# A change to a kernel

A Trainium2 kernel in raw Bass. Each change is traced through the code before it is run; then its result is given, and at the end why.

## The inputs

From the reference program:

~~~python
kernel_name = 'mk_adj_resnorm_d2_adj_r2_546a28'
_drawn_inputs = setup_inputs
def setup_inputs(seed: int=0):
    np.random.seed(seed)
    _w = jnp.asarray
    def _rec_inputs():
        import jax
        import jax.numpy as jnp
        _gk = jax.random.key(seed)
        x = -0.0004776 + 1.001 * jax.random.normal(jax.random.fold_in(_gk, 1), (1354, 512), jnp.float32)
        _a = jax.random.bernoulli(jax.random.fold_in(_gk, 2), 0.00295421, (1354, 1354))
        _a = jnp.logical_or(_a, jnp.eye(1354, dtype=bool))
        _af = _a.astype(jnp.float32)
        adj = _af
        return (x, adj)
    x, adj = _rec_inputs()
    def _L0_gnn_setup():
        import jax, jax.numpy as jnp
        import numpy as np
        N, H, E, HEADS = (1500, 512, 10000, 8)
        DK = H // HEADS
        key = jax.random.key(seed)
        k1, k2, k3, k4 = jax.random.split(key, 4)
        inst_feature = jax.random.normal(k1, (N, H), dtype=jnp.float32)
        rel_pair_index = jax.random.randint(k2, (E, 2), 0, N, dtype=jnp.int64)
        agg = jnp.zeros((N, N), dtype=jnp.float32)
        agg = agg.at[rel_pair_index[:, 0], rel_pair_index[:, 1]].set(1.0)
        agg = agg.at[jnp.arange(N), jnp.arange(N)].set(1.0)
        std = float(np.sqrt(2.0 / (H + DK)))
        Wq = jax.random.normal(k3, (H, H), dtype=jnp.float32) * std
        Wk = jax.random.normal(k4, (H, H), dtype=jnp.float32) * std
        bq = jnp.zeros((H,), dtype=jnp.float32)
        bk = jnp.zeros((H,), dtype=jnp.float32)
        return {'inst_feature': inst_feature, 'aggregator_matrix': agg, 'rel_pair_index': rel_pair_index, 'Wq': Wq, 'bq': bq, 'Wk': Wk, 'bk': bk}
    _L0_gnn_all = _L0_gnn_setup()
    _L0_gnn_in = {k: v for k, v in _L0_gnn_all.items() if k in ('rel_pair_index', 'Wq', 'bq', 'Wk', 'bk')}
    del _L0_gnn_all
    def _L1_gnn_setup():
        import jax, jax.numpy as jnp
        import numpy as np
        N = 4096
        IN_FEATURES = 512
        OUT_FEATURES = 512
        key = jax.random.key(seed)
        k_x, k_adj, k_w, k_b = jax.random.split(key, 4)
        x = jax.random.normal(k_x, (N, IN_FEATURES), dtype=jnp.float32)
        adj = jax.random.uniform(k_adj, (N, N), dtype=jnp.float32)
        stdv = 1.0 / np.sqrt(OUT_FEATURES)
        weight = jax.random.uniform(k_w, (IN_FEATURES, OUT_FEATURES), dtype=jnp.float32, minval=-stdv, maxval=stdv)
        bias = jax.random.uniform(k_b, (OUT_FEATURES,), dtype=jnp.float32, minval=-stdv, maxval=stdv)
        return {'x': x, 'adj': adj, 'weight': weight, 'bias': bias}
    _L1_gnn_all = _L1_gnn_setup()
    _L1_gnn_in = {k: v for k, v in _L1_gnn_all.items() if k in ('weight', 'bias')}
    del _L1_gnn_all
    return {'x': x, 'adj': adj, 'L0_gnn_rel_pair_index': _L0_gnn_in['rel_pair_index'], 'L0_gnn_Wq': _L0_gnn_in['Wq'], 'L0_gnn_bq': _L0_gnn_in['bq'], 'L0_gnn_Wk': _L0_gnn_in['Wk'], 'L0_gnn_bk': _L0_gnn_in['bk'], 'L1_gnn_weight': _L1_gnn_in['weight'], 'L1_gnn_bias': _L1_gnn_in['bias']}
def setup_inputs(seed=0):
    import zlib
    import numpy as np
    out = dict(_drawn_inputs(seed))
    spreads = {'L0_gnn_bq': (0.0, 2.0), 'L0_gnn_bk': (0.0, 2.0)}
    factors = {'L0_gnn_Wq': 40.394, 'L0_gnn_Wk': 46.139, 'L1_gnn_bias': 3.95}
    for name, (base, spread) in spreads.items():
        noise = np.random.default_rng([zlib.crc32(name.encode()), seed]).standard_normal(out[name].shape)
        drawn = base * np.exp(spread * noise) if base else spread * noise
        out[name] = jnp.asarray(drawn.astype(out[name].dtype))
    for name, factor in factors.items():
        out[name] = (out[name] * factor).astype(out[name].dtype)
    return out
~~~

## The kernel

This version passes the check below. Parts that the changes do not touch are left out, as marked.

~~~python
import numpy as np
import concourse.bass as bass
from concourse import mybir
from contextlib import ExitStack
N = 1354
H = 512
E = 10000
HEADS = 8
DK = H // HEADS
P = 128
T = (N + P - 1) // P
LAST = N - (T - 1) * P
NP = T * P
KF = H // P
EP = P
EC = -(-E // EP)
SLOTS = 64
TOP = 8
# ... lines 19 to 27 left out
CASTS_AFTER = {0: (4,), 1: (5,), 2: (6,), 3: (7, 8), 4: (9,), 5: (10,)}
LOOKS_IN = {8: (0, 1, 2, 3), 9: (4, 5, 6, 7)}
LOOK_AT = (0, 3, 6, 9)
# ... lines 31 to 36 stand in the diff
LAST_PARTS = ((0, 320), (320, H))
OUTS = 6
EARLY = 2
RING = 3
YS = 4
GW = H + 2
XS = 64.0
WS = 256.0
# ... lines 45 to 49 left out
FAR = 4096.0
GONE = -1e30
def resnorm_graph(nc, x, adj, pairs, pairs_left, b_qk, w1, b1, adj_t, adj_cols, wq_t, wk_t, adj_diag, out):
    f32, f16, bf16, i32 = mybir.dt.float32, mybir.dt.float16, mybir.dt.bfloat16, mybir.dt.int32
    i16, u8 = mybir.dt.int16, mybir.dt.uint8
    ALU, ACT, AX = mybir.AluOpType, mybir.ActivationFunctionType, mybir.AxisListType
    width = [P] * (T - 1) + [LAST]
    with ExitStack() as ctx:
        def sb(name, shape, dt=f32):
            return ctx.enter_context(nc.sbuf_tensor(name, shape, dt))
        def sem(name):
            return ctx.enter_context(nc.semaphore(name))
# ... lines 62 to 67 stand in the diff
        x_sb = sb("x_sb", [P, T, H])
        xs = sb("xs", [P, 2, T, H], f16)
        x1s = sb("x1s", [P, 2, T, H], f16)
        adjT = sb("adjT", [P, T, NP], f16)
# ... lines 72 to 78 stand in the diff
        whl = sb("whl", [P, 2, KF, H], f16)
        bias_col = sb("bias_col", [P, 2, KF])
        bias_q = sb("bias_q", [P, KF])
        xd = sb("xd", [P, 2, H])
        y = sb("y", [P, 2, H])
# ... lines 84 to 87 left out
        onehot = sb("onehot", [P, P * TOP], f16)
        stackL = sb("stackL", [P, NP], f16)
        bit_eye = sb("bit_eye", [P, T, WP + 1], f16)
        fold_eye = sb("fold_eye", [P, WP], f16)
# ... lines 92 to 98 stand in the diff
        below16 = sb("below16", [P, P], f16)
        slot_of = sb("slot_of", [P, P], f16)
        slot_no = sb("slot_no", [P, P, TOP], f16)
        earlier = sb("earlier", [P, SLOTS])
        col_no = sb("col_no", [P, NP], f16)
# ... lines 104 to 106 left out
        ed_i = sb("ed_i", [P, EC, 2], i32)
# ... lines 108 to 144 left out
        total = sb("total", [P, 1])
# ... lines 146 to 148 left out
        slot = sb("slot", [P, 16])
        slot_i = sb("slot_i", [P, 2], i32)
        count_i = sb("count_i", [P, 1], i32)
        raw = wraw[:, :]
        at = 0
# ... lines 154 to 159 left out
        subs16 = spread.bitcast(f16)
        spread_bf = spread.bitcast(bf16).rearrange("p (a h g) -> p a h g", a=2, h=HEADS)
        vsame16 = vsame.bitcast(f16)[:, 0:P]
        head_of = take(2)
        gsub, q, kk, dx1 = map(take, (GW, H, H, H))
        xsT, xoT, kT_slots = (take(KF * SLOTS) for _ in range(3))
        xsT, xoT = (a.bitcast(f16).rearrange("p (a n) -> p a n", a=2) for a in (xsT, xoT))
        qk = take(KF * P).rearrange("p (k two g) -> p k two g", k=KF, two=2)
        score = take(HEADS * EXTRA).rearrange("p (h g) -> p h g", h=HEADS)
# ... lines 169 to 175 stand in the diff
        d_prob, d_share = flat_stage[:, 0:N], flat_stage[:, N:2 * N]
        d_shareT = flat_stage[:, 2 * N:2 * N + NP].rearrange("p (k i) -> p k i", k=T)
        d_xT, d_qT = y[:, 0, :], y[:, 1, :]
        d_x1, d_y = xd[:, 0, :], xd[:, 1, :]
        x32 = xs[:, :, :, :].rearrange("p a t h -> p (a t h)").bitcast(f32).rearrange("p (t h) -> p t h", t=T)
        kT = x1s[:, :, :, :].rearrange("p a t h -> p (a t h)").bitcast(f32).rearrange("p (k i) -> p k i", k=KF)
# ... lines 182 to 184 left out
        tr = [ctx.enter_context(nc.psum_tensor(f"tr{i}", [P, 512], f32)) for i in range(3)]
# ... lines 186 to 188 left out
        edges_loaded, left_loaded, w1_loaded, wq_loaded, wk_loaded, bias_loaded = map(sem, ("edges_loaded", "left_loaded", "w1_loaded", "wq_loaded", "wk_loaded", "bias_loaded"))
        x_loaded = [sem(f"x_loaded{i}") for i in range(4)]
        adj_loaded = [sem(f"adj_loaded{i}") for i in range(RING)]
        diag_loaded, counts_stored, idx_ready, edges_looked_up = map(sem, ("diag_loaded", "counts_stored", "idx_ready", "edges_looked_up"))
        row_stored, col_stored, row_spread, col_spread = map(sem, ("row_stored", "col_stored", "row_spread", "col_spread"))
        y_stored = [sem(f"y_stored{i}") for i in range(YS)]
        pad_zeroed, consts, slot_consts, late_consts, bit_eye_ready = map(sem, ("pad_zeroed", "consts", "slot_consts", "late_consts", "bit_eye_ready"))
        dve_step, pool_step, edges_split = map(sem, ("dve_step", "pool_step", "edges_split"))
        x_hi, x_lo, w1_hi, w1_lo = map(sem, ("x_hi", "x_lo", "w1_hi", "w1_lo"))
        first_cast, adj_cast, words_done, words_folded, table_ready = map(sem, ("first_cast", "adj_cast", "words_done", "words_folded", "table_ready"))
        first_loaded = [sem(f"first_loaded{i}") for i in range(len(FIRST_PARTS))]
        hot_ready, looked, picked, selected = map(sem, ("hot_ready", "looked", "picked", "selected"))
        sums_done, coefs_ready = map(sem, ("sums_done", "coefs_ready"))
        y_ready, stats_ready, x1_ready, x1_hi, x1_lo = map(sem, ("y_ready", "stats_ready", "x1_ready", "x1_hi", "x1_lo"))
        mix_done, mix_hi, mix_lo, keys_ready, dots_done = map(sem, ("mix_done", "mix_hi", "mix_lo", "keys_ready", "dots_done"))
        moments_ready, root_ready, slot_moments, slot_root = map(sem, ("moments_ready", "root_ready", "slot_moments", "slot_root"))
        top_ready, top_found, flags_ready, numbered, many_ready, many_counted, onehot_ready, compacted = map(sem, ("top_ready", "top_found", "flags_ready", "numbered", "many_ready", "many_counted", "onehot_ready", "compacted"))
        count_ready = sem("count_ready")
        slot_idx_ready, xsub_in, xobj_in, gsub_in = map(sem, ("slot_idx_ready", "xsub_in", "xobj_in", "gsub_in"))
        spread_ready, subs_spread, same_ready = map(sem, ("spread_ready", "subs_spread", "same_ready"))
# ... lines 209 to 217 stand in the diff
        general_in, rows_in, general_step, early_read = map(sem, ("general_in", "rows_in", "general_step", "early_read"))
        turn = sem("turn")
        out_stored = [sem(f"out_stored{i}") for i in range(4)]
        last_stored = [sem(f"last_stored{i}") for i in range(2)]
        block = ctx.enter_context(nc.Block())
        def rows(ap2d, t):
            return ap2d[t * P:t * P + width[t], :]
        KEYS = 1
        KEY_TURNS = 5
        ROWS = KEYS + T * KEY_TURNS
        HEAD_TURNS = 4
        TAIL = 5 + HEADS * HEAD_TURNS
        ROW_TURNS = TAIL + 9
        HALVES = ROWS + T * ROW_TURNS
        MIX = HALVES + 1
        MIX_TURNS = 2
        FINISHED = MIX + KF * MIX_TURNS
# ... lines 235 to 241 stand in the diff
            for t in range(T):
                sp.dma_start(x32[0:width[t], t, :], rows(x, t)).then_inc(general_in, 16)
            sp.wait_ge(map_clear, 1)
            for t in range(T):
                sp.dma_start(rows(live_map, t), d_adj[0:width[t]]).then_inc(map_zeroed, 16)
            sp.wait_ge(map_marked, 16 * EC)
            for t in range(T):
                sp.wait_ge(turn, ROWS + t * ROW_TURNS)
                sp.dma_start(d_adj[0:width[t]], rows(adj, t)).then_inc(rows_in, 16)
                sp.dma_start(d_live[0:width[t]], rows(live_map, t)).then_inc(rows_in, 16)
            sp.wait_ge(turn, FINISHED)
        def general_pool(pool):
            pool.wait_ge(map_idx_ready, 1)
            pool.wait_ge(map_zeroed, 16 * T)
            for c in range(EC):
                nc.gpsimd.indirect_dma_start(
                    out=live_flat, out_offset=bass.IndirectOffsetOnAxis(ap=ed_idx[0:EP, c:c + 1], axis=0),
                    in_=ones[0:EP, 0:1], in_offset=None, bounds_check=N * N - 1, oob_is_err=False).then_inc(map_marked, 16)
                pool.wait_ge(map_marked, 16 * (c + 1))
            pool.wait_ge(turn, FINISHED)
        def general_pe(pe):
            mm = nc.tensor.matmul
            with pe.Fori(0, T) as t:
                at = KEYS + t * KEY_TURNS
                pe.wait_ge(turn, at + 1)
# ... lines 267 to 275 left out
            with pe.Fori(0, T) as t:
                at = ROWS + t * ROW_TURNS
# ... lines 278 to 312 left out
        def general_act(act):
            A = nc.scalar
            with act.Fori(0, T) as t:
                at = KEYS + t * KEY_TURNS
# ... lines 317 to 322 left out
            with act.Fori(0, T) as t:
                at = ROWS + t * ROW_TURNS
                act.wait_ge(turn, at + 2)
                A.copy(d_xT, tr[0][:, :]).then_inc(turn, 1)
                act.wait_ge(turn, at + 4)
# ... lines 328 to 330 left out
                for h in range(HEADS):
                    act.wait_ge(turn, at + 5 + HEAD_TURNS * h + 2)
                    A.activation(d_prob, d_score, ACT.Exp, bias=d_s[:, 4:5], accum_out=d_s[:, 7:8])
                    A.activation(d_s[:, 8:10], d_s[:, 5:7], ACT.Exp).then_inc(turn, 1)
                act.wait_ge(turn, at + TAIL + 2)
# ... lines 336 to 339 left out
                act.wait_ge(turn, at + TAIL + 5)
                A.activation(d_st[:, 10:11], d_st[:, 7:8], ACT.Sqrt, bias=eps[:]).then_inc(turn, 1)
                act.wait_ge(turn, at + TAIL + 7)
                A.activation(d_x1, d_y, ACT.Identity, bias=d_st[:, 9:10], scale=d_st[:, 8:9]).then_inc(turn, 1)
            act.wait_ge(turn, FINISHED)
        def general_dve(dve):
# ... lines 346 to 349 left out
            def step(ins):
                nonlocal k
                k += 1
                ins.then_inc(general_step, 1)
                dve.wait_ge(general_step, base + k)
# ... lines 355 to 360 stand in the diff
            V.memset(d_adj, 0.0).then_inc(map_clear, 1)
            V.memset(d_live, 0.0).then_inc(turn, 1)
            dve.wait_ge(general_in, 16 * T)
            done = k
            with dve.Fori(0, T) as t:
                at = KEYS + t * KEY_TURNS
                dve.wait_ge(turn, at)
                V.tensor_copy(d_x, x32[:, bass.ds(t, 1), :].rearrange("p o h -> p (o h)")).then_inc(turn, 1)
            s = d_s
            with dve.Fori(0, T) as t:
                base = done + t * ROW_STEPS
                k = 0
                at = ROWS + t * ROW_TURNS
                dve.wait_ge(turn, at)
# ... lines 375 to 385 left out
                for h in range(HEADS):
# ... lines 387 to 401 left out
                    if h == 0:
                        ins = V.tensor_scalar(d_share, d_prob, s[:, 14:15], None, ALU.mult)
                    else:
                        ins = V.scalar_tensor_tensor(d_share, d_prob, s[:, 14:15], d_share, ALU.mult, ALU.add)
# ... lines 406 to 429 left out
            V.memset(mix[:, :, :, N:NP], 0.0).then_inc(turn, 1)
            with dve.Fori(0, KF) as f:
                base = done + T * (ROW_STEPS + 2) + f * 3
                k = 0
                at = MIX + f * MIX_TURNS
                dve.wait_ge(turn, at + 1)
                for b, (i, j) in enumerate(SPANS):
                    high = mix[:, 0, bass.ds(f, 1), i:j].rearrange("p o i -> p (o i)")
                    low = mix[:, 1, bass.ds(f, 1), i:j].rearrange("p o i -> p (o i)")
# ... lines 439 to 444 left out
        def last_bank(half):
            return (out_bank(T - 1), tr[0])[half]
        def sum_bank(i):
            return (acc[0], acc[1], tr[2])[i % 3]
        def mix_bank(u):
# ... lines 450 to 455 stand in the diff
        def _(sp):
            sp.dma_start(ed_i[:], pairs.rearrange("(p c) two -> p c two", p=EP)).then_inc(edges_loaded, 16)
            for g, (a, b) in enumerate(FIRST_PARTS):
                sp.dma_start(stage[:, 0:2, a * P:b * P],
                             adj_t[0:2].rearrange("t p c -> p t c")[:, :, a * P:b * P]).then_inc(first_loaded[g], 16)
                if g < 3:
                    sp.dma_start(x_sb[:, a:b, :], x[a * P:b * P, :].rearrange("(t p) h -> p t h", p=P)).then_inc(x_loaded[g], 16)
            sp.dma_start(x_sb[:, T - 2, :], rows(x, T - 2)).then_inc(x_loaded[3], 16)
            sp.dma_start(x_sb[0:64, T - 1, :], x[(T - 1) * P:(T - 1) * P + 64, :]).then_inc(x_loaded[3], 16)
            sp.wait_ge(pad_zeroed, 1)
            sp.dma_start(x_sb[64:LAST, T - 1, :], x[(T - 1) * P + 64:N, :]).then_inc(x_loaded[3], 16)
            def load_adj(t):
                if t >= RING + 2:
                    sp.wait_ge(adj_cast, t - RING - 1)
# ... lines 470 to 488 left out
            sp.dma_start(bias_col[:, :, :], b_qk).then_inc(bias_loaded, 16)
            sp.wait_ge(adj_cast, T - 2)
# ... lines 491 to 498 stand in the diff
                sp.wait_ge(z_normed, n + 1)
                sp.dma_start(rows(out, t), y4(n)[0:width[t]]).then_inc(out_stored[n % 4], 16)
            sp.wait_ge(z_normed, T)
            sp.wait_ge(z_half_normed, 1)
            sp.dma_start(rows(out, OUT_ORDER[-1])[0:64, :], y4(T - 1)[0:64, :]).then_inc(last_stored[0], 16)
            for b in range(4):
                sp.wait_ge(out_stored[b], 16 * len(range(b, T - 1, 4)))
            for half in range(2):
                sp.wait_ge(last_stored[half], 16)
        @block.gpsimd
        def _(pool):
            nc.gpsimd.memset(x_sb[64:P, T - 1, :], 0.0).then_inc(pad_zeroed, 1)
# ... lines 511 to 513 left out
            nc.gpsimd.memset(ones[:], 1.0).then_inc(pool_step, 1)
# ... lines 515 to 530 left out
            nc.gpsimd.memset(earlier[:], 1.0).then_inc(late_consts, 1)
            for half in range(2):
                pool.wait_ge(late_consts, 1 + half)
                part = earlier[64 * half:64 * half + 64, :]
                nc.gpsimd.affine_select(out=part, in_=part, compare_op=ALU.is_gt, fill=0.0,
                                        base=0, pattern=[[-1, SLOTS]], channel_multiplier=1).then_inc(late_consts, 1)
            pool.wait_ge(late_consts, 3)
            nc.gpsimd.iota(col_no[:], pattern=[[1, NP]], base=0, channel_multiplier=0,
                           allow_small_or_imprecise_dtypes=True).then_inc(late_consts, 1)
            pool.wait_ge(idx_ready, 1)
            for c in range(LOOKED):
# ... lines 542 to 547 stand in the diff
                    out=found[0:EP, c:c + 1], out_offset=None, in_=adj_flat,
                    in_offset=bass.IndirectOffsetOnAxis(ap=top_i[0:EP, 3, c:c + 1], axis=0)).then_inc(top_found, 16)
            pool.wait_ge(slot_idx_ready, 1)
            nc.gpsimd.indirect_dma_start(
                out=xobj, out_offset=None, in_=x,
                in_offset=bass.IndirectOffsetOnAxis(ap=slot_i[:, 1:2], axis=0)).then_inc(xobj_in, 16)
            nc.gpsimd.indirect_dma_start(
                out=xsub, out_offset=None, in_=x,
                in_offset=bass.IndirectOffsetOnAxis(ap=slot_i[:, 0:1], axis=0)).then_inc(xsub_in, 16)
# ... lines 557 to 559 left out
            nc.gpsimd.indirect_dma_start(
                out=gsub, out_offset=None, in_=sums_dram,
                in_offset=bass.IndirectOffsetOnAxis(ap=slot_i[:, 0:1], axis=0)).then_inc(gsub_in, 16)
# ... lines 563 to 574 stand in the diff
        def _(act):
            def cast_adj(t):
                act.wait_ge(adj_loaded[t % RING], 16 * (t // RING + (t % RING == 2)))
                nc.scalar.copy(adjT[:, :, t * P:(t + 1) * P],
                               stage[:, t % RING, :].rearrange("p (k i) -> p k i", k=T)).then_inc(adj_cast, 1)
            def cast_first(g):
                a, b = FIRST_PARTS[g]
                act.wait_ge(first_loaded[g], 16)
                nc.scalar.copy(adjT[:, a:b, 0:2 * P].rearrange("p k (t i) -> p t k i", t=2),
# ... lines 584 to 586 left out
            def high_x(g):
                act.wait_ge(x_loaded[g], 16 if g < 3 else 48)
                for t in range(*FIRST_PARTS[g]):
                    nc.scalar.mul(xs[:, 0, t, :], x_sb[:, t, :], XS).then_inc(x_hi, 1)
# ... lines 591 to 595 left out
            for k in range(T):
                nc.scalar.mul(bit_eye[:, k, 0:WP], fold_eye[:], WORD_ONE * 2 ** k).then_inc(bit_eye_ready, 1)
# ... lines 598 to 602 left out
            for i in range(T):
# ... lines 604 to 606 left out
                act.dma_start(sums_dram[i * P:(i + 1) * P, 0:H], y4(i)).then_inc(y_stored[i % YS], 16)
                for t in CASTS_AFTER.get(i, ()):
                    cast_adj(t)
                if i == T - 1:
                    act.dma_start(sums_dram.rearrange("(t p) c -> p t c", p=P)[:, :, H:GW], counts[:, :, :]).then_inc(counts_stored, 16)
                if i == T - 2:
                    act.wait_ge(picked, LOOKS)
                    act.wait_ge(wq_loaded, 16)
                    nc.scalar.mul(wqk_hi[0], wT[:, 0], WQS).then_inc(wqk_hi_ready, 1)
                act.wait_ge(stats_ready, i + 1)
                nc.scalar.activation(x_sb[:, i, :], y4(i), ACT.Identity, bias=st[:, i % 2, 9:10],
                                     scale=st[:, i % 2, 8:9]).then_inc(x1_ready, 1)
                act.wait_ge(x1_ready, i + 1)
                nc.scalar.mul(x1s[:, 0, i, :], x_sb[:, i, :], XS).then_inc(x1_hi, 1)
            def mix_high(u):
                i, j = SPANS[u // KF]
                act.wait_ge(mix_done, u + 1)
                nc.scalar.mul(mix[:, 0, u % KF, i:j], mix_bank(u)[:, 0:j - i], 1.0 / XS).then_inc(mix_hi, 1)
# ... lines 625 to 627 left out
            nc.scalar.mul(wqk_hi[1], wT[:, 1], WQS).then_inc(wqk_hi_ready, 1)
            act.wait_ge(bias_row_loaded, 16)
            nc.scalar.mul(bias_hl[:, 0], bias_row[:, :], WS).then_inc(bias_split, 1)
            for u in range(3):
                mix_high(u)
# ... lines 633 to 639 stand in the diff
            nc.scalar.mul(xoT[:, 0], tr[2][:, 0:KF * SLOTS], XS).then_inc(xoT_hi, 1)
            act.wait_ge(xsub_T, 1)
            nc.scalar.mul(xsT[:, 0], tr[1][:, 0:KF * SLOTS], XS).then_inc(xsT_hi, 1)
            nc.scalar.mul(xo16[:, 0], xobj, XS).then_inc(xo_hi, 1)
            act.wait_ge(k_done, 1)
            act.wait_ge(bias_loaded, 16)
            for k in range(KF):
                last = nc.scalar.activation(kT_slots[:, k * SLOTS:(k + 1) * SLOTS], tr[2][:, k * SLOTS:(k + 1) * SLOTS],
                                            ACT.Identity, bias=bias_col[:, 1, k:k + 1], scale=1.0 / (XS * WQS))
# ... lines 649 to 658 left out
            mix_high(7)
            act.wait_ge(slot_moments, 2)
            root(st[:, 1], eps[:]).then_inc(slot_root, 1)
# ... lines 662 to 672 stand in the diff
                general_act(act)
            for t in range(T):
                act.wait_ge(z_moments, t + 1)
                root(st[:, t % 2], eps[:]).then_inc(z_root, 1)
                act.wait_ge(z_stats, t + 1)
                part = y4(t) if t < T - 1 else y4(t)[:, 0:HALF]
                nc.scalar.activation(part, part, ACT.Identity, bias=st[:, t % 2, 9:10],
                                     scale=st[:, t % 2, 8:9]).then_inc(z_normed, 1)
            act.wait_ge(z_normed, T)
            act.wait_ge(z_half_normed, 1)
            act.dma_start(rows(out, OUT_ORDER[-1])[64:P, :], y4(T - 1)[64:P, :]).then_inc(last_stored[1], 16)
        @block.vector
        def _(dve):
            steps = 0
            def step(ins):
                nonlocal steps
                steps += 1
                ins.then_inc(dve_step, 1)
                dve.wait_ge(dve_step, steps)
# ... lines 692 to 728 left out
            def fold(i):
                bank, new = tr[i % 2], fold_in[:, i % 2, :]
# ... lines 731 to 756 left out
            def pick(n):
                dve.wait_ge(looked, n + 1)
                dve.wait_ge(col_spread, 16)
                part, bank = edge_slice(n), tr[n % 2]
# ... lines 761 to 767 left out
            fits = slot[:, 8:9]
# ... lines 769 to 899 left out
            V.tensor_tensor(onehot[0:EP].rearrange("p (f c) -> p f c", f=P), pos16[0:EP].unsqueeze(1).broadcast_to([EP, P, TOP]),
                            slot_no[0:EP], ALU.is_equal).then_inc(onehot_ready, 1)
            many_candidates()
            dve.wait_ge(compacted, 1)
            step(V.tensor_copy(slot[:, 0:3], acc[3][:, CMP:CMP + 3]))
            V.tensor_copy(slot_i[:], slot[:, 0:2]).then_inc(slot_idx_ready, 1)
            sub, col, valid = slot[:, 3:4], slot[:, 1:2], slot[:, 2:3]
            step(V.tensor_scalar(slot[:, 5:6], valid, -1.0, FAR, ALU.add, ALU.mult))
            step(V.tensor_tensor(sub, slot[:, 0:1], slot[:, 5:6], ALU.add))
            eye = ident[0:64, 0:64]
            step(V.tensor_scalar(subs16[0:64, 0:64], eye, sub[0:64], None, ALU.mult))
            step(V.tensor_scalar(subs16[0:64, 64:128], eye, sub[0:64], None, ALU.mult))
            V.tensor_scalar(subs16[0:64, 128:192], eye, col[0:64], None, ALU.mult).then_inc(spread_ready, 1)
# ... lines 913 to 924 stand in the diff
            dve.wait_ge(same_ready, 1)
            dup_row, dup_key, rep, keep = small[:, 0:1], small[:, 1:2], small[:, 2:3], small[:, 3:4]
            junk = small[:, 16:80]
            step(V.tensor_tensor_reduce(out=junk, in0=same[:, 0:SLOTS], in1=earlier[:], scale=1.0, scalar=0.0,
                                        op0=ALU.mult, op1=ALU.max, accum_out=dup_row))
            step(V.tensor_tensor_reduce(out=junk, in0=keq, in1=earlier[:], scale=1.0, scalar=0.0,
                                        op0=ALU.mult, op1=ALU.max, accum_out=dup_key))
# ... lines 932 to 940 stand in the diff
            V.scalar_tensor_tensor(xsT[:, 1], tr[1][:, 0:KF * SLOTS], XS, xsT[:, 0], ALU.mult, ALU.subtract).then_inc(xsT_ready, 1)
            dve.wait_ge(w1_hi, 1)
            V.scalar_tensor_tensor(whl[:, 1], w1_raw, WS, whl[:, 0], ALU.mult, ALU.subtract).then_inc(w1_lo, 1)
            dve.wait_ge(xo_hi, 1)
# ... lines 945 to 951 stand in the diff
                                              kT_slots[:, k * SLOTS:(k + 1) * SLOTS].unsqueeze(1).broadcast_to([P, 2, SLOTS]),
                                              ALU.add, ALU.mult)
# ... lines 954 to 956 left out
            gone = slot[:, 6:7]
# ... lines 958 to 961 left out
            high, middle, low = (score_part[:, n] for n in range(3))
# ... lines 963 to 966 left out
            V.tensor_tensor(low[0:64], rest[0:64], middle[0:64], ALU.subtract).then_inc(dve_step, 1)
# ... lines 968 to 970 left out
            V.tensor_tensor(spread_bf[:, 0], eye_bf[:, :].unsqueeze(1).broadcast_to([P, HEADS, SLOTS]),
                            high.unsqueeze(2).broadcast_to([P, HEADS, SLOTS]), ALU.mult).then_inc(scores_ready, 1)
            V.tensor_tensor(spread_bf[0:64, 1], eye_bf[0:64].unsqueeze(1).broadcast_to([64, HEADS, SLOTS]),
                            low[0:64].unsqueeze(2).broadcast_to([64, HEADS, SLOTS]), ALU.mult).then_inc(scores_ready, 1)
# ... lines 975 to 1000 left out
            norm_a, norm_b = st[:, 0], st[:, 1]
# ... lines 1002 to 1017 left out
            V.scalar_tensor_tensor(vsame16[64:P], same[64:P], vv[64:P], vsame16[64:P], ALU.mult, ALU.subtract).then_inc(shares_ready, 1)
# ... lines 1019 to 1024 left out
            step(V.scalar_tensor_tensor(q, gsub[:, 0:H], n[:, 2:3], q, ALU.mult, ALU.add))
            mix_low(6)
            dve.wait_ge(mixed, 1)
            step(V.scalar_tensor_tensor(q, tr[2][:, :], 1.0 / (XS * VS), q, ALU.mult, ALU.add))
            moments(norm_b, q).then_inc(slot_moments, 1)
            mix_low(7)
            dve.wait_ge(slot_root, 1)
            step(scale_shift(norm_a))
# ... lines 1033 to 1050 stand in the diff
                general_dve(dve)
            def finish_stats(t):
                dve.wait_ge(z_root, t + 1)
# ... lines 1054 to 1059 stand in the diff
                dve.wait_ge(z_ready, t + 1)
                if t >= 2:
                    dve.wait_ge(z_normed, t - 1)
# ... lines 1063 to 1067 left out
            for n, (a, b) in enumerate(LAST_PARTS):
                part = y4(t)[:, a:b]
                dve.wait_ge(out_done, T + n)
# ... lines 1071 to 1073 left out
                ins = V.bn_stats(last_st[:, 6 * n:6 * n + 6], part)
                if n == 0:
                    ins.then_inc(dve_step, 1)
# ... lines 1077 to 1083 left out
            part = y4(t)[:, HALF:H]
            V.tensor_scalar(part, part, st[:, t % 2, 8:9], st[:, t % 2, 9:10], ALU.mult, ALU.add).then_inc(z_half_normed, 1)
        @block.tensor
        def _(pe):
            mm = nc.tensor.matmul
# ... lines 1089 to 1107 left out
            def look(n):
                part = edge_slice(n)
# ... lines 1110 to 1151 left out
            def mix_rows(first, last):
                for u, k in MIX_ORDER[first:last]:
                    i, j = SPANS[u // KF]
                    f = u % KF
                    if k == 0 and 2 <= u < 4:
                        pe.wait_ge(y_ready, T - 3 + u)
                    elif k == 0 and u >= 4:
# ... lines 1159 to 1169 stand in the diff
            mm(acc[3][:, TOT:TOT + TOP], ones16[0:EP, :], flag[0:EP, :], start=True, stop=True).then_inc(numbered, 1)
            mix_rows(31, 37)
            pe.wait_ge(onehot_ready, 1)
            for c in range(TOP):
                last = mm(acc[3][:, CMP:CMP + 3], onehot[0:EP, c:P * TOP:TOP], top3[0:EP, c, :], start=(c == 0), stop=(c == TOP - 1))
            last.then_inc(compacted, 1)
            pe.wait_ge(many_ready, 1)
            mm(tr[1][:, 0:1], ones16[0:EP, :], many16[0:EP, :], start=True, stop=True).then_inc(many_counted, 1)
            mix_rows(37, 42)
            pe.wait_ge(spread_ready, 1)
            mm(tr[0][:, 0:192], ones16[0:64, :], subs16[0:64, 0:192], start=True, stop=True).then_inc(subs_spread, 1)
# ... lines 1181 to 1213 left out
            mm(tr[1][:, :], ones_bf[0:64, :], spread_bf[0:64, 1].rearrange("p h g -> p (h g)"), start=False, stop=True).then_inc(scores_spread, 1)
            mm(tr[2][:, HEADS:HEADS + 1], same[0:64, :], small[0:64, 3:4], start=True, stop=True).then_inc(live_done, 1)
# ... lines 1216 to 1218 left out
            mm(tr[2][:, :], vsame16, xo16[:, 0], start=True, stop=False)
            mm(tr[2][:, :], vsame16[0:64, :], xo16[0:64, 1], start=False, stop=True).then_inc(mixed, 1)
            mix_rows(88, 117)
            pe.wait_ge(change_ready, 1)
            for k in range(KF):
# ... lines 1224 to 1234 stand in the diff
            def weigh(bank, n, columns):
                t = OUT_ORDER[n]
                for k in range(KF):
                    for m, (a, b) in enumerate(((0, 0), (0, 1), (1, 0))):
                        last = mm(bank, mix[:, a, k, t * P:(t + 1) * P], whl[:, b, k, columns], start=(k == 0 and m == 0), stop=False)
                return last
            for n in range(EARLY):
                last = weigh(out_bank(n)[:, :], n, slice(0, H))
            last.then_inc(early_read, 1)
            with overflow(pe):
                for n in range(EARLY):
                    mm(out_bank(n)[:, :], ones16[:], whl[:, 0, 0, :], start=False, stop=True)
                general_pe(pe)
                for n in range(EARLY):
                    weigh(out_bank(n)[:, :], n, slice(0, H))
# ... lines 1250 to 1263 stand in the diff
                if n >= OUTS:
                    pe.wait_ge(z_ready, n - OUTS + 1)
                else:
                    pe.wait_ge(mix_lo, (4, 4, 9, 10, 11, 12)[n])
                if n < T - 1:
                    weigh(out_bank(n)[:, :], n, slice(0, H))
                    correct(out_bank(n)[:, :], n, slice(0, H))
            for n, (a, b) in enumerate(LAST_PARTS):
# ... lines 1272 to 1307 left out
~~~

## The check

Each version is built for the chip and then run in the instruction-level simulator with its race detector on. The run must end, and the outputs must be finite and agree with the reference within bounds. A version can fail by a data race, a semaphore race, a deadlock, NaN or inf, wrong values, a read of memory that it has not written, or a refusal by the build. The simulator fills memory that was never written with NaN and refuses most reads of bytes that still belong to an earlier tile.

## Change 1, to the kernel above

~~~diff
--- before.py
+++ after.py
@@ -31,6 +31,11 @@
 MIX_ORDER = [(u, k) for k in range(T - 1) for u in range(2)] + [(u, T - 1) for u in range(2)] + [(u, k) for u in range(2, 12) for k in range(T)]
 OUT_ORDER = (*range(5), T - 1, *range(5, T - 1))
 BIAS_ROW = SLOTS - 1
+EVEN = 64
+ODD = LAST - EVEN
+CAP = BIAS_ROW - ODD
+BACK_PARTS = ((0, 1), (1, 5), (T - 1, T), (5, T - 1))
+BACK_BEFORE = {0: 0, 1: 1, 5: 2, 6: 3}
 SPANS = [(0, 512), (512, 1024), (1024, N)]
 UNITS = KF * len(SPANS)
 HALF = H // 2
@@ -62,6 +67,7 @@
         row_dram = nc.dram_tensor("row_dram", [LEFT * EP], f16, kind="Internal").ap()
         col_dram = nc.dram_tensor("col_dram", [LEFT * EP], u8, kind="Internal").ap()
         sums_dram = nc.dram_tensor("sums_dram", [NP, GW], f32, kind="Internal").ap()
+        x1_dram = nc.dram_tensor("x1_dram", [N, H], f32, kind="Internal").ap()
         live_map = nc.dram_tensor("live_map", [N, N], f32, kind="Internal").ap()
         live_flat = live_map.rearrange("i (j o) -> (i j) o", o=1)
         adj_flat = adj.rearrange("i (j o) -> (i j) o", o=1)
@@ -72,7 +78,7 @@
         stage = sb("stage", [P, RING, NP])
         flat_stage = stage[:, :, :].rearrange("p r n -> p (r n)")
         w1_raw = flat_stage[:, 0:KF * H].rearrange("p (k o) -> p k o", k=KF)
-        col_rows = flat_stage[0:BIAS_ROW, KF * H:KF * H + N]
+        col_rows = flat_stage[:, KF * H:KF * H + N]
         counts = sb("counts", [P, T, 2])
         wraw = sb("wraw", [P, 3 * KF * H])
         wT = sb("wT", [P, 2, KF, H])
@@ -92,7 +98,12 @@
         folded = sb("folded", [P, WP], i32)
         fold_in = sb("fold_in", [P, 2, WP], i32)
         table = sb("table", [P, P], f16)
-        stackR = sb("stackR", [P, 2, H], f16)
+        stackR = sb("stackR", [P, H], f16)
+        adj_tail = sb("adj_tail", [P, NP], f16)
+        free = KF * H + N
+        x1_odd = flat_stage[0:SLOTS, free:free + H]
+        x1_tail = flat_stage[:, free + H:free + H + H // 2].bitcast(f16)
+        back_i = sb("back_i", [SLOTS, 1], i32)
         ident = sb("ident", [P, P])
         ones = sb("ones", [P, P])
         ones16 = sb("ones16", [P, P], f16)
@@ -169,7 +180,7 @@
         assert at <= 3 * KF * H
         bias_row = raw[0:1, 3 * KF * H - 2 * H:3 * KF * H - H]
         bias_hl = raw[0:1, 3 * KF * H - H:3 * KF * H].bitcast(f16).rearrange("p (a h) -> p a h", a=2)
-        dT = onehot[:, 0:2 * KF * SLOTS].rearrange("p (a n) -> p a n", a=2)
+        dT = onehot[:, :].rearrange("p (a k two s) -> p a k two s", a=2, k=KF, two=2)
         mix = xs[:, :, :, :].rearrange("p a t h -> p (a t h)").rearrange("p (a k i) -> p a k i", a=2, k=KF)
         d_adj, d_live, d_mask, d_score = (raw[:, n * N:(n + 1) * N] for n in range(4))
         d_x = raw[:, 4 * N:4 * N + H]
@@ -209,9 +220,12 @@
         xsub_T, xobj_T, xsT_ready, xoT_ready, q_done, k_done = map(sem, ("xsub_T", "xobj_T", "xsT_ready", "xoT_ready", "q_done", "k_done"))
         xsT_hi, xoT_hi, xo_hi, xo_lo, wqk_hi_ready, wqk_lo_ready = map(sem, ("xsT_hi", "xoT_hi", "xo_hi", "xo_lo", "wqk_hi_ready", "wqk_lo_ready"))
         cols_in, cols_laid, scores_ready, scores_spread = map(sem, ("cols_in", "cols_laid", "scores_ready", "scores_spread"))
+        tail_laid, odd_zeroed, odd_in, odd_laid = map(sem, ("tail_laid", "odd_zeroed", "odd_in", "odd_laid"))
+        x1_stored, back_ready, row_ready, x1_scattered = map(sem, ("x1_stored", "back_ready", "row_ready", "x1_scattered"))
+        x1_back = [sem(f"x1_back{i}") for i in range(len(BACK_PARTS))]
         live_done, exps_in, exps_done, shares_ready, mixed = map(sem, ("live_done", "exps_in", "exps_done", "shares_ready", "mixed"))
         qk_read, change_ready, change_T, dT_hi, dT_lo = map(sem, ("qk_read", "change_ready", "change_T", "dT_hi", "dT_lo"))
-        dS_done, right_hi, right_lo, low_ready = map(sem, ("dS_done", "right_hi", "right_lo", "low_ready"))
+        dS_done, right_hi, right_lo = map(sem, ("dS_done", "right_hi", "right_lo"))
         bias_row_loaded, bias_split, biased, ones_laid, out_done, z_ready, z_moments, z_root = map(sem, ("bias_row_loaded", "bias_split", "biased", "ones_laid", "out_done", "z_ready", "z_moments", "z_root"))
         z_stats, z_normed, z_half_normed = map(sem, ("z_stats", "z_normed", "z_half_normed"))
         map_clear, map_idx_ready, map_zeroed, map_marked = map(sem, ("map_clear", "map_idx_ready", "map_zeroed", "map_marked"))
@@ -235,7 +249,7 @@
         ROW_STEPS = 8 + HEADS * 11 + 3 + 3
         def overflow(eng):
             eng.wait_ge(count_ready, 1)
-            return eng.If(eng.value_load(count_i[0:1, 0:1], min_val=0, max_val=E) > SLOTS)
+            return eng.If(eng.value_load(count_i[0:1, 0:1], min_val=0, max_val=E) > CAP)
         def general_sp(sp):
             sp.wait_ge(turn, KEYS)
             sp.wait_ge(early_read, 1)
@@ -355,6 +369,8 @@
             dve.wait_ge(counts_stored, 16)
             for b in range(YS):
                 dve.wait_ge(y_stored[b], 16 * len(range(b, T, YS)))
+            for part in x1_back:
+                dve.wait_ge(part, 16)
             step(V.tensor_scalar(pos_all, ed_ok[0:EP], -float(N * N), float(N * N), ALU.mult, ALU.add))
             step(V.tensor_tensor(pos_all, pos_all, ed_lin[0:EP], ALU.add))
             V.tensor_copy(ed_idx[0:EP], pos_all).then_inc(map_idx_ready, 1)
@@ -450,6 +466,8 @@
             return acc[(2, 4, 0, 1)[u % 4]]
         def y4(t):
             return (y if t % 4 < 2 else xd)[:, t % 2, :]
+        def twice(bank):
+            return bank[:, 0:KF * SLOTS].rearrange("p (k s) -> p k s", k=KF).unsqueeze(2).broadcast_to([P, KF, 2, SLOTS])
         def edge_slice(n):
             return slice(n * EB * EP, min((n + 1) * EB, LEFT) * EP)
         @block.sync
@@ -491,8 +509,30 @@
             sp.dma_start(w1_raw, w1.rearrange("(k p) o -> p k o", p=P)).then_inc(w1_loaded, 16)
             sp.dma_start(wT[:, 0], wq_t.rearrange("(k p) o -> p k o", p=P)).then_inc(wq_loaded, 16)
             sp.dma_start(wT[:, 1], wk_t.rearrange("(k p) o -> p k o", p=P)).then_inc(wk_loaded, 16)
+            for half in range(2):
+                sp.dma_start(adj_tail[EVEN * half:EVEN * half + EVEN, 0:N], adjT[0:EVEN, T - 1, 0:N]).then_inc(tail_laid, 16)
+            for t in range(T):
+                sp.wait_ge(x1_ready, t + 1)
+                sp.dma_start(rows(x1_dram, t), x_sb[0:width[t], t, :]).then_inc(x1_stored, 16)
+            sp.wait_ge(x1_hi, T)
+            sp.dma_start(x1_tail[0:EVEN, :], x1s[0:EVEN, 0, T - 1, :]).then_inc(tail_laid, 16)
+            sp.wait_ge(x1_lo, T)
+            sp.dma_start(x1_tail[EVEN:P, :], x1s[0:EVEN, 1, T - 1, :]).then_inc(tail_laid, 16)
+            sp.wait_ge(odd_zeroed, 1)
+            sp.dma_start(x1_odd[CAP:BIAS_ROW, :], x_sb[EVEN:LAST, T - 1, :]).then_inc(odd_in, 16)
+            sp.wait_ge(ones_laid, 1)
+            for half in range(2):
+                sp.dma_start(stackL[SLOTS * half + CAP:SLOTS * half + BIAS_ROW, 0:N], adjT[EVEN:LAST, T - 1, 0:N]).then_inc(odd_laid, 16)
             sp.wait_ge(bias_split, 2)
-            sp.dma_start(stackR[BIAS_ROW:BIAS_ROW + 1, :, :], bias_hl[:, :, :]).then_inc(biased, 16)
+            for half in range(2):
+                at = SLOTS * half + BIAS_ROW
+                sp.dma_start(stackR[at:at + 1, :], bias_hl[:, half, :]).then_inc(biased, 16)
+            sp.wait_ge(x1_scattered, 16)
+            for n, (a, b) in enumerate(BACK_PARTS):
+                if b < T:
+                    sp.dma_start(x_sb[:, a:b, :], x1_dram[a * P:b * P, :].rearrange("(t p) h -> p t h", p=P)).then_inc(x1_back[n], 16)
+                else:
+                    sp.dma_start(x_sb[0:LAST, a, :], rows(x1_dram, a)).then_inc(x1_back[n], 16)
             with overflow(sp):
                 general_sp(sp)
             for n, t in enumerate(OUT_ORDER[:-1]):
@@ -542,6 +582,8 @@
                 nc.gpsimd.indirect_dma_start(
                     out=ed_adj[0:EP, c:c + 1], out_offset=None, in_=adj_flat,
                     in_offset=bass.IndirectOffsetOnAxis(ap=ed_idx[0:EP, c:c + 1], axis=0)).then_inc(edges_looked_up, 16)
+            pool.wait_ge(adj_cast, T - 2)
+            nc.gpsimd.memset(x1_odd, 0.0).then_inc(odd_zeroed, 1)
             pool.wait_ge(top_ready, 1)
             for c in range(TOP):
                 nc.gpsimd.indirect_dma_start(
@@ -563,12 +605,20 @@
             pool.wait_ge(adj_cast, T - 2)
             nc.gpsimd.indirect_dma_start(
                 out=col_rows, out_offset=None, in_=adj_cols,
-                in_offset=bass.IndirectOffsetOnAxis(ap=slot_i[0:BIAS_ROW, 0:1], axis=0)).then_inc(cols_in, 16)
+                in_offset=bass.IndirectOffsetOnAxis(ap=slot_i[:, 0:1], axis=0)).then_inc(cols_in, 16)
             pool.wait_ge(ones_laid, 1)
             for rows_in in (cols_in, xsub_in, xobj_in, gsub_in):
                 pool.wait_ge(rows_in, 16)
-            nc.gpsimd.tensor_copy(stackL[0:BIAS_ROW, 0:N], col_rows).then_inc(cols_laid, 1)
-            pool.wait_ge(cols_laid, 1)
+            nc.gpsimd.tensor_copy(stackL[0:CAP, 0:N], col_rows[0:CAP]).then_inc(cols_laid, 1)
+            nc.gpsimd.tensor_copy(stackL[SLOTS:SLOTS + CAP, 0:N], col_rows[SLOTS:SLOTS + CAP]).then_inc(cols_laid, 1)
+            pool.wait_ge(cols_laid, 2)
+            pool.wait_ge(back_ready, 1)
+            pool.wait_ge(row_ready, 1)
+            pool.wait_ge(x1_stored, 16 * T)
+            nc.gpsimd.indirect_dma_start(
+                out=x1_dram, out_offset=bass.IndirectOffsetOnAxis(ap=back_i[:, 0:1], axis=0),
+                in_=q[0:SLOTS, :], in_offset=None, bounds_check=N - 1, oob_is_err=False).then_inc(x1_scattered, 16)
+            pool.wait_ge(x1_scattered, 16)
             with overflow(pool):
                 general_pool(pool)
         @block.scalar
@@ -633,7 +683,7 @@
             act.wait_ge(w1_loaded, 16)
             nc.scalar.mul(whl[:, 0], w1_raw, WS).then_inc(w1_hi, 1)
             act.wait_ge(late_consts, 4)
-            nc.scalar.activation(stackL[0:64, :], col_no[0:64, :], ACT.Identity, bias=ones[0:64, 0:1], scale=0.0).then_inc(ones_laid, 1)
+            nc.scalar.activation(stackL[:, :], col_no[:, :], ACT.Identity, bias=ones[:, 0:1], scale=0.0).then_inc(ones_laid, 1)
             mix_high(3)
             act.wait_ge(xobj_in, 16)
             act.wait_ge(xobj_T, 1)
@@ -662,11 +712,10 @@
             mix_high(8)
             mix_high(9)
             act.wait_ge(change_T, 1)
-            nc.scalar.mul(dT[:, 0, :], tr[0][:, 0:KF * SLOTS], XS).then_inc(dT_hi, 1)
-            act.wait_ge(change_ready, 1)
-            nc.scalar.mul(stackR[64:P, 0, :], dx1[64:P, :], WS).then_inc(right_hi, 1)
+            nc.scalar.mul(dT[:, 0], twice(tr[0]), XS).then_inc(dT_hi, 1)
             act.wait_ge(dS_done, 1)
-            nc.scalar.mul(stackR[0:BIAS_ROW, 0, :], tr[2][0:BIAS_ROW, :], 1.0 / XS).then_inc(right_hi, 1)
+            for at in (SLOTS, 0):
+                nc.scalar.mul(stackR[at:at + BIAS_ROW, :], tr[2][at:at + BIAS_ROW, :], 1.0 / XS).then_inc(right_hi, 1)
             mix_high(10)
             mix_high(11)
             with overflow(act):
@@ -913,12 +962,11 @@
             dve.wait_ge(many_counted, 1)
             step(V.scalar_tensor_tensor(total[:], tr[1][:, 0:1], 2.0 * SLOTS, seen[:, TOP - 1:TOP], ALU.mult, ALU.add))
             V.tensor_scalar(count_i[:], total[:], float(E), None, ALU.min).then_inc(count_ready, 1)
-            step(V.tensor_scalar(fits, total[:], float(SLOTS), None, ALU.is_le))
-            dve.wait_ge(late_consts, 4)
-            V.tensor_scalar(stackL[64:P, :], col_no[64:P, :], sub[64:P], None, ALU.is_equal).then_inc(low_ready, 1)
+            step(V.tensor_scalar(fits, total[:], float(CAP), None, ALU.is_le))
             mix_low(2)
             V.tensor_scalar(head_of[:, 0:1], row_no[:, 0:1], float(DK), None, ALU.is_lt)
             V.tensor_scalar(head_of[:, 1:2], row_no[:, 0:1], float(DK), None, ALU.is_ge)
+            dve.wait_ge(late_consts, 4)
             dve.wait_ge(subs_spread, 1)
             step(V.tensor_scalar(same, tr[0][:, 0:P], sub, None, ALU.is_equal))
             V.scalar_tensor_tensor(keq, tr[0][:, P:P + SLOTS], col, same[:, 0:SLOTS], ALU.is_equal, ALU.mult).then_inc(same_ready, 1)
@@ -932,9 +980,13 @@
             step(V.scalar_tensor_tensor(rep, dup_row, 0.0, valid, ALU.is_equal, ALU.mult))
             step(V.tensor_tensor(rep, rep, fits, ALU.mult))
             step(V.scalar_tensor_tensor(keep, dup_key, 0.0, valid, ALU.is_equal, ALU.mult))
+            step(V.tensor_scalar(slot[0:SLOTS, 10:11], rep[0:SLOTS], -FAR, FAR, ALU.mult, ALU.add))
+            V.tensor_tensor(back_i[:, :], slot[0:SLOTS, 10:11], slot[0:SLOTS, 0:1], ALU.add).then_inc(back_ready, 1)
             dve.wait_ge(bias_split, 1)
             V.scalar_tensor_tensor(bias_hl[:, 1], bias_row[:, :], WS, bias_hl[:, 0], ALU.mult, ALU.subtract).then_inc(bias_split, 1)
             mix_low(3)
+            dve.wait_ge(odd_in, 16)
+            step(V.tensor_scalar(x1_odd, x1_odd, fits[0:SLOTS], None, ALU.mult))
             dve.wait_ge(xoT_hi, 1)
             V.scalar_tensor_tensor(xoT[:, 1], tr[2][:, 0:KF * SLOTS], XS, xoT[:, 0], ALU.mult, ALU.subtract).then_inc(xoT_ready, 1)
             dve.wait_ge(xsT_hi, 1)
@@ -945,7 +997,7 @@
             V.scalar_tensor_tensor(xo16[0:64, 1], xobj[0:64], XS, xo16[0:64, 0], ALU.mult, ALU.subtract).then_inc(xo_lo, 1)
             dve.wait_ge(q_done, 1)
             dve.wait_ge(keys_ready, 1)
-            dve.wait_ge(biased, 16)
+            dve.wait_ge(biased, 16 * 2)
             for k in range(KF):
                 last = V.scalar_tensor_tensor(qk[:, k], tr[1][:, k * SLOTS:(k + 1) * SLOTS].unsqueeze(1).broadcast_to([P, 2, SLOTS]),
                                               bias_q[:, k:k + 1],
@@ -1033,18 +1085,19 @@
             step(V.tensor_scalar(kk, kk, norm_a[:, 8:9], norm_a[:, 9:10], ALU.mult, ALU.add))
             dve.wait_ge(slot_root, 2)
             step(scale_shift(norm_b))
-            step(V.tensor_scalar(q, q, norm_b[:, 8:9], norm_b[:, 9:10], ALU.mult, ALU.add))
-            step(V.tensor_tensor(dx1, q, kk, ALU.subtract))
-            V.tensor_scalar(dx1, dx1, rep, None, ALU.mult).then_inc(change_ready, 1)
+            V.tensor_scalar(q, q, norm_b[:, 8:9], norm_b[:, 9:10], ALU.mult, ALU.add).then_inc(row_ready, 1)
+            dve.wait_ge(row_ready, 1)
+            step(V.tensor_tensor(dx1[0:SLOTS], q[0:SLOTS], kk[0:SLOTS], ALU.subtract))
+            V.scalar_tensor_tensor(dx1[0:SLOTS], dx1[0:SLOTS], rep[0:SLOTS], x1_odd, ALU.mult, ALU.add).then_inc(change_ready, 1)
             mix_low(8)
             mix_low(9)
             dve.wait_ge(dT_hi, 1)
-            V.scalar_tensor_tensor(dT[:, 1, :], tr[0][:, 0:KF * SLOTS], XS, dT[:, 0, :], ALU.mult, ALU.subtract).then_inc(dT_lo, 1)
+            for two in range(2):
+                V.scalar_tensor_tensor(dT[:, 1, :, two], tr[0][:, 0:KF * SLOTS].rearrange("p (k s) -> p k s", k=KF), XS, dT[:, 0, :, two],
+                                       ALU.mult, ALU.subtract).then_inc(dT_lo, 1)
             dve.wait_ge(right_hi, 1)
-            V.scalar_tensor_tensor(stackR[64:P, 1, :], dx1[64:P, :], WS, stackR[64:P, 0, :], ALU.mult, ALU.subtract).then_inc(right_lo, 1)
-            dve.wait_ge(right_hi, 2)
-            V.scalar_tensor_tensor(stackR[0:BIAS_ROW, 1, :], tr[2][0:BIAS_ROW, :], 1.0 / XS, stackR[0:BIAS_ROW, 0, :],
-                                   ALU.mult, ALU.subtract).then_inc(right_lo, 1)
+            low = slice(SLOTS, SLOTS + BIAS_ROW)
+            V.scalar_tensor_tensor(stackR[low, :], tr[2][low, :], 1.0 / XS, stackR[low, :], ALU.mult, ALU.subtract).then_inc(right_lo, 1)
             mix_low(10)
             mix_low(11)
             with overflow(dve):
@@ -1054,6 +1107,8 @@
                 scale_shift(st[:, t % 2]).then_inc(z_stats, 1)
             for t in range(T - 1):
                 dve.wait_ge(out_done, t + 1)
+                if t in BACK_BEFORE:
+                    dve.wait_ge(x1_back[BACK_BEFORE[t]], 16)
                 if t >= 4:
                     dve.wait_ge(out_stored[t % 4], 16 * (t // 4))
                 V.scalar_tensor_tensor(y4(t), out_bank(t)[:, :], 1.0 / WS, x_sb[:, OUT_ORDER[t], :], ALU.mult, ALU.add).then_inc(z_ready, 1)
@@ -1159,11 +1214,14 @@
                         pe.wait_ge(mix_lo, u - 3)
                     if u == 0:
                         pe.wait_ge(x1_lo, k + 1)
-                    for half in range(2):
-                        ins = mm(mix_bank(u)[:, 0:j - i], x1s[0:width[k], half, k, f * P:(f + 1) * P], adjT[0:width[k], k, i:j],
-                                 start=(k == 0 and half == 0), stop=(k == T - 1 and half == 1))
-                    if k == T - 1:
-                        ins.then_inc(mix_done, 1)
+                    if k < T - 1:
+                        for half in range(2):
+                            mm(mix_bank(u)[:, 0:j - i], x1s[:, half, k, f * P:(f + 1) * P], adjT[:, k, i:j],
+                               start=(k == 0 and half == 0), stop=False)
+                    else:
+                        pe.wait_ge(tail_laid, 16 * 4)
+                        mm(mix_bank(u)[:, 0:j - i], x1_tail[:, f * P:(f + 1) * P], adj_tail[:, i:j],
+                           start=False, stop=True).then_inc(mix_done, 1)
             mix_rows(0, 31)
             pe.wait_ge(flags_ready, 1)
             mm(acc[3][:, PRE:PRE + TOP], below16[0:EP, :], flag[0:EP, :], start=True, stop=True)
@@ -1224,11 +1282,11 @@
                 last = nc.tensor.transpose(tr[0][:, k * SLOTS:(k + 1) * SLOTS], dx1[0:64, k * P:(k + 1) * P], ident[0:64, 0:64])
             last.then_inc(change_T, 1)
             mix_rows(117, 122)
-            pe.wait_ge(dT_lo, 1)
+            pe.wait_ge(dT_lo, 2)
             pe.wait_ge(w1_lo, 1)
             for k in range(KF):
                 for n, (a, b) in enumerate(((0, 0), (0, 1), (1, 0))):
-                    last = mm(tr[2][0:64, :], dT[:, a, k * SLOTS:(k + 1) * SLOTS], whl[:, b, k, :],
+                    last = mm(tr[2][:, :], dT[:, a, k].rearrange("p two s -> p (two s)"), whl[:, b, k, :],
                               start=(k == 0 and n == 0), stop=(k == KF - 1 and n == 2))
             last.then_inc(dS_done, 1)
             mix_rows(122, UNITS * T)
@@ -1250,14 +1308,12 @@
             def correct(bank, n, columns):
                 t = OUT_ORDER[n]
                 if n == 0:
-                    pe.wait_ge(cols_laid, 1)
-                    pe.wait_ge(low_ready, 1)
+                    pe.wait_ge(cols_laid, 2)
+                    pe.wait_ge(odd_laid, 16 * 2)
                     pe.wait_ge(right_hi, 2)
-                    pe.wait_ge(right_lo, 2)
-                    pe.wait_ge(biased, 16)
-                for half in range(2):
-                    last = mm(bank, stackL[:, t * P:(t + 1) * P], stackR[:, half, columns], start=False, stop=(half == 1))
-                last.then_inc(out_done, 1)
+                    pe.wait_ge(right_lo, 1)
+                    pe.wait_ge(biased, 16 * 2)
+                mm(bank, stackL[:, t * P:(t + 1) * P], stackR[:, columns], start=False, stop=True).then_inc(out_done, 1)
             for n in range(EARLY):
                 correct(out_bank(n)[:, :], n, slice(0, H))
             for n in range(EARLY, T):
~~~

### Trace

1. Hunks in order.
- Constants: EVEN=64, ODD=LAST-64, CAP, BACK_PARTS, BACK_BEFORE.
- DRAM tensor `x1_dram`.
- `col_rows` widened to 128 partitions. `stackR` becomes [P,H], and `adj_tail`, `x1_odd`, `x1_tail`, `back_i` are new. `dT` becomes the whole of `onehot`.
- Semaphores: 12 new, `low_ready` removed. Overflow threshold is now CAP.
- general_dve waits for `x1_back`. `twice` is added.
- SP: tail copies, x1 stores, odd rows, bias in two rows, reloads.
- Pool: memset of `x1_odd`, wider gather, two copies, scatter.
- ACT: ones over all of `stackL`, doubled `dT`, two `stackR` writes.
- DVE: fits, `back_i`, masked `x1_odd`, `dx1`, `dT` low, `stackR` low, waits before the residual.
- PE: single tail matmul, 128-wide dS, single correction matmul.

2. Numbers. T=11, LAST=1354-1280=74, ODD=10, CAP=63-10=53. Stack rows are slots 0..52, odd rows 53..62, bias 63, and the same again at 64..127. In `flat_stage`, w1 takes 0:2048, `col_rows` 2048:3402, `x1_odd` 3402:3914 and `x1_tail` 3914:4170. The stage holds 3*1408=4224, so these fit without overlap.

3. Could stage bytes still be in use when these are written? SP writes `x1_tail` after `sp.wait_ge(adj_cast, T - 2)`, which is 9 casts, t=2..10. Pool has `pool.wait_ge(adj_cast, T - 2)` before its memset. The first-part casts sit on ACT's strict FIFO. SP writes rows 53..62 of `x1_odd` only after `odd_zeroed`. Closed.

4. Is all of the tail operand written? `adj_tail[0:64]` and `[64:128]` both take `adjT[0:64, 10, 0:N]`. `x1_tail` takes the high part below and the low part above. The matmul reads `adj_tail[:, i:j]` with j at most 1354, so the unwritten columns 1354..1407 are never read. Four DMAs give `tail_laid` 64, and `pe.wait_ge(tail_laid, 16 * 4)` takes only the full sum. That meets the Trainium skill's DMA page, where only the full count means landed data.

5. Does that wait close a cycle? MIX_ORDER reaches k=10 at entries 20 and 21, inside `mix_rows(0, 31)`. SP reaches the last tail copy after x1_ready 11, x1_hi 11 and x1_lo 11. Those come from ACT and DVE before anything PE sends from mix units, and k=10 of unit 0 already waited for x1_lo 11. SP's next waits are odd_zeroed, ones_laid and bias_split 2. Pool's memset needs cast 10, which ACT issues after i=5, while the looks begin at 8. `ones_laid` comes after three mix units, which need tail_laid already issued. DVE waits for odd_in after issuing bias_split 2, and odd_in needs neither. No cycle.

6. Arithmetic of the missing rows. The tail matmul covers rows 0..63 of tile 10. Rows 64..73 must come from the stack: `x1_odd[53:63]` holds their x1, and both halves of `stackL` rows 53..62 hold `adjT[64:74, 10]`. `dx1 = (q - kk)*rep + x1_odd`; in rows 53..62 rep is 0 when total is at most 53. Above 53, fits zeroes both rep and `x1_odd`, and the general path computes the full mix. Neither doubling nor omission results.

7. High and low in one `stackR`. dS is `XS*WS`, scaled by 1/XS to WS. ACT writes 64..126 first, then 0..62. DVE waits for right_hi 1, so its in-place subtraction on 64..126 follows the proper write. Bias rows 63 and 127 take high and low. One 128-row matmul sums both. PE waits right_hi 2, right_lo 1, biased 32, cols_laid 2 and odd_laid 32, the complete totals.

8. Does ACT's second read of `tr[2]` collide with DVE's read? ACT reads partitions 0..62 (quadrants 0, 1) and DVE 64..126 (quadrants 2, 3). The Trainium skill's PSUM page reports different quadrants of one bank as clean. Both only read, so there is no data hazard either.

9. `dT`: 2*4*2*64=1024 equals P*TOP. `twice` has shape [P,4,2,64], three free dimensions. DVE writes `two`=0 and 1 with one increment each, and PE waits for 2. The old `onehot` readers finish at `compacted`, long before on DVE's chain. Scaled x1 of about 5*64=320 is safe in fp16.

10. `stackL`: ACT writes all rows after late_consts 4. Pool copies rows 0..52 and 64..116, and SP copies the odd rows; all wait for ones_laid and are disjoint. Start partitions of compute writes are 0 and 64. Columns beyond N stay 1 and feed only output rows past 1354, never stored. Earlier scratch uses of rows 64..127 would be in omitted lines.

11. The removed low-row block moved `late_consts` past the `head_of` instructions. Does `row_no` lose its order? The visible late_consts increments belong to `earlier` and `col_no`, and `earlier` is still read after the moved wait. The writer of `row_no` is left out. Pool issues the `top_found` gathers after its constants, and the DVE compaction chain depends on those; nothing printed shows a loss.

12. The residual. `back_i` = slot + 4096*(1-rep), so non-representatives exceed N-1 and are dropped by the bounds check. Representatives are unique rows, as the skill's DMA page requires for scatter indices. The scatter waits for back_ready, row_ready and x1_stored 176. `q` is next overwritten only in the general path, which waits for all `x1_back`.

13. Reloads into `x_sb`. They follow x1_scattered, which follows every store. The odd_in read is waited for by DVE before row_ready. ACT's and DVE's readers ended by x1_hi 11 and x1_lo 11. Output n=0 waits part 0, n=1 part (1,5), n=5 tile 10, n=6 tiles 5..9. The final output is tile 9, covered by n=6. The reload of tile 10 writes 74 rows; rows above keep finite values.

14. General path: `turn` advances only after DVE's x1_back waits, so SP's loads into raw and xs and writes over the stage come late. The first such writes follow mix_low(11), when PE has finished with `x1_tail`.

15. Space: stackR -1024 bytes, adj_tail +2816, back_i a few. Growth is under 2 KiB; the total cannot be formed from printed declarations. Semaphores grow by 11.

16. Weighing. No certain fault was met. The riskiest new access is the reload of `x_sb` from `x1_dram` after the scatter, closed by `sp.wait_ge(x1_scattered, 16)` behind `pool.wait_ge(x1_stored, 16 * T)`. Remaining doubt lies in the omitted `row_no` writer, hidden aliases and the space total. The forecast is a pass.

Verdict before the run: it passes the check (chance of passing: 82 in 100).

### Result

The version passed the check. It also gave the right result on a Trainium2 chip.

## Why change 1 passed

A near version failed with a semaphore race:

~~~text
SemaphoreRace: DVE (I-1734) waits for semaphore $225 biased >= 16, which can be met by SP (I-128) (incremented it to 16) and also by SP (I-129) (incremented it to 32): on hardware the wait may pass after either.
~~~

From that version to this one:

~~~diff
--- before.py
+++ after.py
@@ -998,5 +998,5 @@
             dve.wait_ge(q_done, 1)
             dve.wait_ge(keys_ready, 1)
-            dve.wait_ge(biased, 16)
+            dve.wait_ge(biased, 16 * 2)
             for k in range(KF):
                 last = V.scalar_tensor_tensor(qk[:, k], tr[1][:, k * SLOTS:(k + 1) * SLOTS].unsqueeze(1).broadcast_to([P, 2, SLOTS]),
~~~

The change splits one bias copy into two. SP now runs `sp.dma_start(stackR[at:at + 1, :], bias_hl[:, half, :]).then_inc(biased, 16)` for each half, so `biased` goes 0, 16, 32. DVE must wait for both before its `qk` loop, and `dve.wait_ge(biased, 16 * 2)` does that: 32 needs both full increments.

The near version kept `dve.wait_ge(biased, 16)`. The message names exactly that pair: SP (I-128) brings `biased` to 16, SP (I-129) to 32, and DVE (I-1734) may pass after either. The rule behind the message is that, where DMAs such as these two raise one semaphore by equal amounts, an increment which a `>=` wait does not count must be ordered after the wait or after the increments that it counts; here the second copy's increment is ordered after neither. The Trainium skill's DMA page gives the hardware ground: engines of two transfers in flight on one semaphore post their +1s independently, so 16 does not show that the first copy landed, still less the second. Before the change, one DMA raised `biased` to 16 only, which protected that same line.

The wait probably guards the source `bias_hl`, which lies in the `raw` scratch, but the offsets of `qk` and its neighbours are left out. PE, the reader of `stackR`, has its own `pe.wait_ge(biased, 16 * 2)`. The other repeated DMAs also have full-total waits: `tail_laid` 16 * 4, `odd_laid` 16 * 2, `x1_stored` 16 * T.

The trace in hindsight. The forecast was right. Step 7 came closest to the deciding rule: it gives the complete totals for PE, `biased` at 32 among them. The separate DVE wait before the `qk` loop, the one the near version broke, appears in no step, so that risk was left open. Step 11 rested on the left-out writer of `row_no`, step 10 on left-out scratch uses of `stackL`, and step 15 on a space total that cannot be formed. The build and the clean simulator run settle space, and show no race over `row_no` or `stackL` in that run; the right result on the chip is one further run.

To carry over. When one DMA becomes several on the same semaphore, look up every wait on it, on every engine, and check that each asks for the new full total, or that the increments it does not count are ordered after the wait or after those it counts, including waits that guard the source of the copy and not its destination.
